# A change to a kernel

A Trainium2 kernel in raw Bass. Each change is traced through the code before it is run; then its result is given, and at the end why.

## The inputs

From the reference program:

~~~python
kernel_name = 'mk_xattn_ffn_d2_seqx_r4_2a03cb'
~~~

The reference program's inputs, by name, type and shape:

~~~text
x: float32 [4, 512, 512]
ctx_2048: float32 [4, 1024, 512]
mask_BxS2_bk0: bool [4, 1024]
L0_xattn_decay: float32 []
L0_xattn_W_in: float32 [512, 512]
L0_xattn_b_in: float32 [512]
L0_xattn_W_out: float32 [512, 512]
L0_xattn_b_out: float32 [512]
L0_xattn_gamma: float32 [512]
L0_xattn_beta: float32 [512]
L0_ffn_SU_ug: float32 [512]
L0_ffn_SU_dp: float32 [2048]
L0_ffn_Wscale_ug: float32 [4096]
L0_ffn_Wscale_dp: float32 [512]
L0_ffn_W_up: float32 [2048, 512]
L0_ffn_W_gate: float32 [2048, 512]
L0_ffn_W_down: float32 [512, 2048]
L1_ffn_gate_kernel: float32 [512, 32]
L1_ffn_gate_proj: float32 [32, 512, 192]
L1_ffn_up_proj: float32 [32, 512, 192]
L1_ffn_down_proj: float32 [32, 192, 512]
~~~

## The kernel

This version passes the check below. Parts that the changes do not touch are left out, as marked.

~~~python
from contextlib import ExitStack
import numpy as np
import concourse.bass as bass
from concourse import mybir
F32 = mybir.dt.float32
F16 = mybir.dt.float16
U8 = mybir.dt.uint8
I32 = mybir.dt.int32
ALU = mybir.AluOpType
ACT = mybir.ActivationFunctionType
AXX = mybir.AxisListType.X
P = 128
B, S, D, T2 = 4, 512, 512, 1024
KC = D // P
TT = S // P
NT = B * TT
INTER = 2048
FC = INTER // P
NE, M, TOPK = 32, 192, 8
ML = M - P
GU = 2 * M
EW = KC * GU + 2 * D
EH = EW // 2
EL = KC * GU + D
E16 = EW + EL
NTOK = B * S
NTILE = NTOK * TOPK // P + NE
TABLE = NTILE + 8
LIST = NTOK // P
TW = D + NE
U = 8
PU = 2 * U
AHEAD = U - 3
V = 4
NEWTON = 13
MAGIC = 0x5F3759DF
KEYC = T2 // P
EPS = 1e-5
W_S = 256.0
U_S = 32.0
N_S = 32.0
H_S = 64.0
C_S = 64.0
P_S = 1024.0
E_S = 64.0
C_BIN, C_SUG, C_SDP, C_WU, C_WG, C_DEC = 0, KC, 2 * KC, 2 * KC + FC, 2 * KC + 2 * FC, 2 * KC + 3 * FC
NCOL = C_DEC + 1
Q_ROUND = {0: 4, 1: 5, 2: 6, 3: 8}
R_ROUND = {0: 7, 1: 9, 2: 10, 3: 11}
CHOOSE = (None, 3, 3, 2)
def half_keys(n):
    return slice(n * T2 // 2, (n + 1) * T2 // 2)
def copied_before(q):
    return KC * (q + min(q, B))
# ... lines 55 to 70 left out
def wait(eng, sem, value):
    if isinstance(value, int) and value <= 0:
        return
    eng.wait_ge(sem, value)
def wait_apart(eng, sem, value, passed):
    eng.wait_ge(sem, value)
    eng.sem_inc(passed, 1)
def build(nc, a_x, a_ctxT, a_ctx, a_mask, a_winT, a_woutT, a_cols, a_rows, a_wug, a_wdT,
          a_gk, a_exp, a_ident, a_had, a_tri, d_exp, d_list, d_tok, a_out):
    ctx = ExitStack()
    with ctx:
        def sb(name, shape, dt):
            return ctx.enter_context(nc.sbuf_tensor(name, shape, dt))
        def sem(name):
            return ctx.enter_context(nc.semaphore(name))
        X = sb("X", [P, NT * D], F32)
        HT = sb("HT", [P, 8192], F32)
        Z = sb("Z", [P, TT, D], F32)
        SUMM = sb("SUMM", [P, B, D], F32)
        ROWS = sb("ROWS", [P, 4, D], F32)
        COLS = sb("COLS", [P, NCOL], F32)
        BIG = sb("BIG", [P, 24576], F32)
        EX = sb("EX", [P, 3072], F32)
# ... lines 94 to 98 left out
        SG = sb("SG", [P, 2, FC], F32)
# ... lines 100 to 106 left out
        gkl = sb("gkl", [P, KC, NE], F16)
        tri = sb("tri", [P, 4, P], F16)
        RT = sb("RT", [P, 4, TT, NE], F32)
        G = sb("G", [P, 2, TT, NE], F32)
        SEL = sb("SEL", [P, TT, NE], F16)
        SELS = sb("SELS", [P, NE], F16)
        M8 = sb("M8", [P, TT, 8], F32)
        RS = sb("RS", [P, 2, TT], F32)
        RI = sb("RI", [P, 3, TT * NE], I32)
        RP = sb("RP", [P, TT * NE], F32)
        EOFF = sb("EOFF", [P, TT, NE], F32)
        POS = sb("POS", [P, 2, TT, 8], I32)
        IDS = sb("IDS", [P, NT], I32)
        IDC = sb("IDC", [P, 2, TT], I32)
        TROW = sb("TROW", [P, TABLE], F32)
        first = sb("first", [1, 16], F32)
        PS = ctx.enter_context(nc.psum_tensor("PS", [P, 8, 512], F32))
        def f16(t, start, shape):
            n = int(np.prod(shape)) // 2
            v = t[:, start:start + n].bitcast(F16)
            if len(shape) == 2:
                return v.rearrange("p (a b) -> p a b", a=shape[0])
            return v
        def f32(t, start, shape):
            v = t[:, start:start + int(np.prod(shape))]
            if len(shape) == 2:
                return v.rearrange("p (a b) -> p a b", a=shape[0])
            return v
# ... lines 135 to 141 left out
        WA = [f32(X, TT * D, (FC, P)), f32(X, 2 * TT * D, (FC, P)), f32(HT, 2048, (FC, P))]
        WB = f32(X, 3 * TT * D, (FC, P))
# ... lines 144 to 151 left out
        def had_hi(b, k):
            return hid[:, bass.ds((b % 2) * (2 * KC * S) + k * S, S)]
        def had_lo(b, k):
            return hid[:, bass.ds((b % 2) * (2 * KC * S) + (KC + k) * S, S)]
        Z16 = Z[:, :, :].bitcast(F16)
        uh = [Z16[:, :, k * 2 * P:k * 2 * P + P] for k in range(KC)]
        ul = [Z16[:, :, k * 2 * P + P:(k + 1) * 2 * P] for k in range(KC)]
        gs = [EX[:, i * 512:(i + 1) * 512] for i in range(2)]
# ... lines 160 to 172 left out
        pr = EX[:, 1024:2048]
        pTh = f16(EX, 2048, (KEYC, P))
        pTl = f16(EX, 2560, (KEYC, P))
        spare_rows = BIG[:, 23552:23552 + NE * LIST].bitcast(I32)
        est = [HT[:, 4096 + i * EH:4096 + (i + 1) * EH] for i in range(2)]
        eoh = f16(HT, 4096 + 2 * EH, (EH,))
        eol = f16(HT, 4096 + 2 * EH + EH // 2, (EH,))
        rh = f16(SUMM[:, :, :].rearrange("p b d -> p (b d)"), 0, (KC, S))
        rl = f16(SUMM[:, :, :].rearrange("p b d -> p (b d)"), KC * S // 2, (KC, S))
        we = f16(BIG, 0, (2 * E16,))
        o = E16
        xg = [BIG[:, o + i * TW:o + (i + 1) * TW] for i in range(U)]
        o += U * TW
        yt = [BIG[:, o + i * D:o + (i + 1) * D] for i in range(V)]
        o += V * D
        xh = [f16(BIG, o + i * D // 2, (KC, P)) for i in range(2)]
# ... lines 189 to 193 left out
        o += 4 * P
        eah = [f16(BIG, o + i * P, (2 * P,)) for i in range(2)]
        eal = [f16(BIG, o + (2 + i) * P, (2 * P,)) for i in range(2)]
        zrow = BIG[:, o + 4 * P:o + 4 * P + TW]
        o = [0]
        def ex(n, dt=F32, p=P):
            v = EX[0:p, o[0]:o[0] + n]
            o[0] += n
            return v if dt is F32 else v.bitcast(dt)
        IDX = ex(NE * LIST + 1, I32)
        TCMP = ex(TABLE // 2, F16)
        CE = ex(1)
        CI = ex(2, I32)
        CH = ex(1, F16)
        TWK = ex(4 * TABLE, p=1).rearrange("p (a t) -> p a t", a=4)
        TAB = ex(5 * TABLE, I32, p=1).rearrange("p (a t) -> p a t", a=5)
        TCUM = ex(NE, I32, p=1)
        GIX = ex(U, I32)
        def xt(tile):
            return X[:, bass.ds(tile * D, D)]
        s_const, s_rows, s_wio, s_x, s_gk, s_mask, s_out = (sem(n) for n in (
# ... lines 215 to 229 left out
        s_z, s_h = sem("mixer_ln_step"), sem("normalised")
# ... lines 231 to 236 left out
        s_passed, s_ppassed, s_spassed = sem("wait_passed"), sem("pool_wait_passed"), sem("sync_wait_passed")
        s_bias, s_val = sem("bias_ready"), sem("valid_ready")
        s_cth, s_ctl, s_cnh, s_cnl = (sem(n) for n in ("keys_hi", "keys_lo", "values_hi", "values_lo"))
# ... lines 240 to 243 left out
        s_gkh, s_gkl, s_rc0 = sem("router_hi"), sem("router_lo"), sem("router_consts")
        s_lg, s_L, s_m8, s_mr, s_sel, s_dif, s_rex, s_gx, s_gs, s_grc, s_G = (sem(n) for n in (
            "logits_product", "logits_ready", "top8_ready", "top8_replaced", "selection_ready", "logits_minus_max",
            "router_exp", "selected_exp", "selected_sum", "selected_inverse", "routing_weights_ready"))
        s_rkp, s_rk, s_ro, s_pos, s_idc, s_ss = (sem(n) for n in (
            "rank_product", "rank_copied", "place_step", "places_ready", "batch_ids_ready", "selected_so_far"))
        s_ids = [sem(f"ids_listed{i}") for i in range(2)]
        s_idu = sem("places_used")
        s_lst, s_zst, s_gst, s_res, s_zr, s_spare, s_idx = (sem(n) for n in (
            "lists_cleared", "tokens_stored", "routing_weights_stored", "residual_stored", "zero_row_ready",
            "spare_rows_cleared", "lists_landed"))
        s_tp, s_tq, s_tab = sem("table_product"), sem("table_step"), sem("tables_ready")
        s_wl = sem("expert_landed")
        s_gi = sem("tile_rows_ready")
        s_xg = [sem(f"tile_gathered{i}") for i in range(U)]
        s_add = [sem(f"tile_added{i}") for i in range(V)]
        s_xt, s_xh, s_xl, s_ug, s_es, s_ea, s_at, s_ah2, s_al2, s_ed, s_y = (sem(n) for n in (
# ... lines 261 to 264 left out
        def _(sp):
# ... lines 266 to 274 left out
            sp.dma_start(ROWS[:, :, :], a_rows).then_inc(s_rows, 16)
            sp.dma_start(ident[:, :], a_ident).then_inc(s_rows, 16)
            sp.dma_start(had[:, :, :], a_had).then_inc(s_rows, 16)
            sp.dma_start(tri[:, :, :], a_tri).then_inc(s_rows, 16)
            sp.wait_ge(s_rc0, 1)
            sp.dma_start(d_list.rearrange("(p c) a -> p (c a)", p=P), spare_rows).then_inc(s_lst, 16)
            sp.dma_start(gk[:, :, :], a_gk.rearrange("(k p) e -> p k e", p=P)).then_inc(s_gk, 16)
            sp.wait_ge(s_wd[2], 16)
            for c in range(FC // 2):
# ... lines 284 to 318 left out
            def load_keys(b):
                sp.wait_ge(s_ctl, b + 1)
                sp.dma_start(cTst, a_ctxT[b].rearrange("(k p) t -> p k t", p=P)).then_inc(s_cT, 16)
            def load_values(b):
                if b:
                    sp.wait_ge(s_cnl, b)
                sp.dma_start(cNst, a_ctx[b].rearrange("(c p) d -> p c d", p=P)).then_inc(s_cN, 16)
            def store_routed(b):
                rows = d_tok[b * S:(b + 1) * S, :].rearrange("(t p) w -> p t w", p=P)
                sp.wait_ge(s_h, TT * (R_ROUND[b] + 1))
                sp.dma_start(rows[:, :, 0:D], Z[:, :, :]).then_inc(s_zst, 16)
                sp.wait_ge(s_G, b + 1)
                sp.dma_start(rows[:, :, D:TW], G[:, b % 2, :, :]).then_inc(s_gst, 16)
            sp.wait_ge(s_dn, B * FC)
            load_values(0)
            sp.wait_ge(s_eo, 1 + 64 * NE)
            load_keys(1)
            load_values(1)
            load_keys(2)
            load_values(2)
            store_routed(0)
            load_keys(3)
            load_values(3)
            store_routed(1)
            store_routed(2)
            for b in range(B):
                sp.wait_ge(s_xr, TT * (b + 1))
                sp.dma_start(a_out[b * S:(b + 1) * S, :].rearrange("(t p) d -> p t d", p=P),
                             X[:, b * TT * D:(b + 1) * TT * D].rearrange("p (t d) -> p t d", d=D)).then_inc(s_res, 16)
            store_routed(3)
            def load_expert(e, h):
                src = d_exp[bass.ds(e, 1), :, :].rearrange("a p w -> p (a w)")
                sp.dma_start(we[:, h * E16:(h + 1) * E16], src).then_inc(s_wl, 16)
            load_expert(0, 0)
            sp.wait_ge(s_wl, 16)
            load_expert(1, 1)
            sp.wait_ge(s_zr, 1)
            sp.dma_start(d_tok[NTOK:NTOK + P, :], zrow).then_inc(s_spare, 16)
            sp.dma_start(a_out[NTOK:NTOK + P, :], zrow[:, 0:D]).then_inc(s_spare, 16)
            for i in range(2):
                sp.wait_ge(s_ids[i], B // 2 * 16 * TT * TOPK)
            sp.dma_start(IDX[:, 0:NE * LIST], d_list.rearrange("(p c) a -> p (c a)", p=P)).then_inc(s_idx, 16)
            sp.wait_ge(s_tab, 1)
            with sp.Fori(1, NE // 2) as i:
                for h in range(2):
                    wait_apart(sp, s_wl, i * 32 + 16 * h, s_spassed)
                    done = sp.value_load(TCUM[0:1, bass.ds(i * 2 + (h - 2), 1)], min_val=1, max_val=NTILE + 1)
                    sp.wait_ge(s_ed, done)
                    load_expert(i * 2 + h, h)
            for w in range(V):
                sp.wait_ge(s_add[w], 16 + 16 * (NTILE // V))
        @block.gpsimd
        def _(pool):
            pool.iota(spare_rows, pattern=[[0, NE * LIST]], base=NTOK, channel_multiplier=1).then_inc(s_rc0, 1)
            pool.iota(IDS[:, :], pattern=[[P, NT]], base=0, channel_multiplier=1).then_inc(s_rc0, 1)
            pool.iota(EOFF[:, :, :], pattern=[[0, TT], [LIST, NE]], base=1, channel_multiplier=0,
                      allow_small_or_imprecise_dtypes=True).then_inc(s_rc0, 1)
            pool.memset(SELS[:, :], 0.0).then_inc(s_ss, 1)
            pool.iota(TROW[:, :], pattern=[[1, TABLE]], base=0, channel_multiplier=0,
                      allow_small_or_imprecise_dtypes=True).then_inc(s_rc0, 1)
            for w in range(V):
                pool.dma_start(first[:, 4 * w:4 * w + 4], a_x[0:1, 4 * w:4 * w + 4]).then_inc(s_add[w], 16)
            pool.sem_inc(s_idu, 1)
            pool.sem_inc(s_eo, 1)
            pool.sem_inc(s_ed, 1)
            def load_slice(s):
                pool.dma_start(WA[s % 3], a_wdT[:, s * P:(s + 1) * P].rearrange("(c p) d -> p c d", p=P))\
                    .then_inc(s_wd[s % 3], 16)
# ... lines 387 to 389 left out
            for s in range(4):
                pool.wait_ge(s_wd[s % 3], 16 * (s // 3 + 1))
                src, dst = WA[s % 3], WB
                for n, h in enumerate((1, 2)):
# ... lines 394 to 397 left out
                    pool.tensor_tensor(q[:, :, 0, :], i[:, :, 0, :], i[:, :, 1, :], ALU.add).then_inc(s_fly, 1)
                    pool.tensor_tensor(q[:, :, 1, :], i[:, :, 0, :], i[:, :, 1, :], ALU.subtract).then_inc(s_fly, 1)
                    src, dst = dst, src
                if s == 2:
                    pool.wait_ge(s_sl, 1)
                    load_slice(3)
            pool.wait_ge(s_lst, 16)
            with pool.Fori(0, B // 2) as it:
                for j in range(2):
                    wait_apart(pool, s_pos, it * 2 + (j + 1), s_ppassed)
                    for t in range(TT):
                        for c in range(TOPK):
                            pool.indirect_dma_start(d_list, bass.IndirectOffsetOnAxis(ap=POS[:, j, t, c:c + 1], axis=0),
                                                    IDC[:, j, t:t + 1], None).then_inc(s_ids[j], 16)
                for j in range(2):
                    pool.wait_ge(s_ids[j], it * (16 * TT * TOPK) + 16 * TT * TOPK)
                pool.sem_inc(s_idu, 1)
            pool.wait_ge(s_idx, 16)
            pool.wait_ge(s_tab, 1)
            pool.wait_ge(s_zst, 16 * B)
            pool.wait_ge(s_gst, 16 * B)
            pool.wait_ge(s_res, 16 * B)
            pool.wait_ge(s_spare, 32)
            def gather(t, u, n):
                col = pool.value_load(TAB[0:1, 3, bass.ds(t, 1)], min_val=0, max_val=NE * LIST)
                if n is not None:
                    pool.wait_ge(s_add[u % V], n * 16 + 16)
                pool.tensor_copy(GIX[:, u:u + 1], IDX[:, bass.ds(col, 1)]).then_inc(s_gi, 1)
                wait_apart(pool, s_gi, t + 1, s_ppassed)
                pool.indirect_dma_start(xg[u], None, d_tok, bass.IndirectOffsetOnAxis(ap=GIX[:, u:u + 1], axis=0))\
                    .then_inc(s_xg[u], 16)
            def add(t, u):
                first = pool.value_load(TAB[0:1, 4, bass.ds(t, 1)], min_val=0, max_val=NTILE - 1)
                for w in range(V):
                    pool.wait_ge(s_add[w], ((first + (V - 1 - w)) // V) * 16 + 16)
                wait_apart(pool, s_y, t + 1, s_ppassed)
                pool.indirect_dma_start(a_out, bass.IndirectOffsetOnAxis(ap=GIX[:, u:u + 1], axis=0), yt[u % V], None,
                                        compute_op=ALU.add).then_inc(s_add[u % V], 16)
            for t in range(AHEAD):
                gather(t, t, None)
            for u in range(U):
                gather(u + AHEAD, (u + AHEAD) % U, (u + AHEAD - U) // V + 1 if u + AHEAD >= U else None)
                add(u, u)
            with pool.Fori(1, NTILE // U) as it:
                for u in range(U):
                    t = it * U + u
                    gather(t + AHEAD, (u + AHEAD) % U, it * (U // V) + (u + AHEAD - U) // V + 1)
                    add(t, u)
        @block.scalar
        def _(act):
            act.wait_ge(s_const, 16)
            act.activation(sm[:, 0:1], COLS[:, C_DEC:C_DEC + 1], ACT.Sigmoid).then_inc(s_dec, 1)
            def fold_split_hi(s):
                act.wait_ge(s_fly, 4 * (s + 1))
                wait(act, s_w2p, 4 * s)
                act.activation(Sh, WA[s % 3], ACT.Copy, scale=W_S).then_inc(s_sh, 1)
            def fold_hi(s):
                act.wait_ge(s_w2p, 4 * s + 4)
                act.activation(w2h[:, :, s * P:(s + 1) * P], PS[:, 4:8, :].rearrange("p g (c n) -> p (g c) n", n=P), ACT.Copy,
                               scale=1.0 / N_S).then_inc(s_w2h, 1)
            def ffn_weights_hi(first, last):
                for c in range(first, last):
                    act.wait_ge(s_ws[c], 16)
                    if c >= 4:
                        act.wait_ge(s_wul, c - 1)
                    act.activation(wug[:, c, 0:KC * 512], wst[c].rearrange("p k f -> p (k f)"), ACT.Copy, scale=W_S)\
                        .then_inc(s_wuh, 1)
# ... lines 465 to 470 left out
            def chunk_hi(b, k):
                transposed_hi(b * 4 + (k + 1), uh[k], 2 + k % 2, COLS[:, C_SUG + k:C_SUG + k + 1])
# ... lines 473 to 481 left out
            def split_half(e, h):
                act.wait_ge(s_est[h], e * 16 + 16)
                act.wait_ge(s_eo, e * 64 + (1 + 32 * h))
                act.activation(eoh, est[h], ACT.Copy, scale=E_S).then_inc(s_eh, 1)
# ... lines 486 to 495 left out
                        split_half(b * (FC // 2) + i, p)
            fold_split_hi(0)
            act.wait_ge(s_summ, B)
            act.wait_ge(s_lst, 16)
            fold_hi(0)
            fold_split_hi(1)
            ffn_weights_hi(0, 2)
# ... lines 503 to 518 left out
            def round_hi(q, k, dst, bank):
                transposed_hi(q * 4 + (k + 1), dst, bank, H_S)
# ... lines 521 to 601 left out
            def tile_hi(t, p):
                landed = act.value_load(TAB[0:1, 1, bass.ds(t, 1)], min_val=16, max_val=16 * NE)
                act.wait_ge(s_wl, landed)
                act.wait_ge(s_xt, t + 1)
                act.activation(xh[p], PS[:, p, :].rearrange("p (k n) -> p k n", n=P), ACT.Copy, scale=H_S).then_inc(s_xh, 1)
            def tile_silu(t, p):
                act.wait_ge(s_ug, t + 1)
                act.activation(eg[p], PS[:, 2 + p, 0:M], ACT.Silu, scale=1.0 / (H_S * E_S)).then_inc(s_es, 1)
            def hidden_hi(t, p):
                act.wait_ge(s_at, t + 1)
                act.activation(eah[p], PS[:, 4, 0:2 * P], ACT.Copy).then_inc(s_ah2, 1)
            act.wait_ge(s_tab, 1)
            tile_hi(0, 0)
            tile_hi(1, 1)
            tile_silu(0, 0)
            with act.Fori(0, NTILE // U) as it:
                for u in range(U):
                    t = it * U + u
                    tile_hi(t + 2, u % 2)
                    hidden_hi(t, u % 2)
                    tile_silu(t + 1, (u + 1) % 2)
        @block.vector
        def _(dve):
            v = nc.vector
            v.memset(ones, 1.0).then_inc(s_pre, 1)
# ... lines 627 to 723 left out
            def ln_apply(b, dst, used):
                normalise(used, b * TT, nw[:, 2, :], dst)
            def summ(b):
                return SUMM[:, :, :].rearrange("p b d -> p (b d)")[:, bass.ds(b * D, D)]
# ... lines 728 to 741 left out
            def split_half(e, h):
                dve.wait_ge(s_eh, e * 2 + (h + 1))
                if h == 0:
                    v.scalar_tensor_tensor(eol, est[0], E_S, eoh, ALU.mult, ALU.subtract).then_inc(s_el, 1)
                else:
                    nl = EL - EH
                    v.scalar_tensor_tensor(eol[:, 0:nl], est[1][:, 0:nl], E_S, eoh[:, 0:nl], ALU.mult, ALU.subtract)\
                        .then_inc(s_el2, 1)
                    dve.wait_ge(s_el2, e + 1)
                    v.scalar_tensor_tensor(eoh[ML:P, nl:EH], est[1][ML:P, nl:EH], E_S, eoh[ML:P, nl:EH],
                                           ALU.mult, ALU.subtract).then_inc(s_el, 1)
# ... lines 753 to 827 left out
            def round_lo(q, k, hi, lo, bank):
                dve.wait_ge(s_thi, copied_before(q) + k + 1)
                v.scalar_tensor_tensor(lo, PS[:, bank, :], H_S, hi, ALU.mult, ALU.subtract).then_inc(s_tlo, 1)
# ... lines 831 to 879 left out
            def choose(b):
# ... lines 881 to 897 left out
                dve.wait_ge(s_gx, b + 1)
                v.reduce_sum(RS[:, 0, :], RT[:, 1, :, :], AXX).then_inc(s_gs, 1)
                dve.wait_ge(s_gs, b + 1)
                v.reciprocal(RS[:, 1, :], RS[:, 0, :]).then_inc(s_grc, 1)
                dve.wait_ge(s_grc, b + 1)
                wait(dve, s_gst, 16 * (b - 1))
                v.scalar_tensor_tensor(G[:, j, :, :], RT[:, 1, :, :], 1.0 / E_S,
                                       RS[:, 1, :].unsqueeze(2).to_broadcast([P, TT, NE]), ALU.mult, ALU.mult).then_inc(s_G, 1)
            def place(b):
                steps, j = b * (6 + TT), b % 2
                dve.wait_ge(s_rkp, b + 1)
                v.tensor_copy(RI[:, 0, :], PS[:, 7, 0:TT * NE]).then_inc(s_rk, 1)
                dve.wait_ge(s_rk, b + 1)
                v.tensor_scalar(RI[:, 1, :], RI[:, 0, :], P - 1, 9, ALU.bitwise_and, ALU.logical_shift_left).then_inc(s_ro, 1)
                v.tensor_scalar(RI[:, 2, :], RI[:, 0, :], 7, None, ALU.logical_shift_right).then_inc(s_ro, 1)
                dve.wait_ge(s_ro, steps + 2)
                v.tensor_tensor(RP[:, :], RI[:, 1, :], RI[:, 2, :], ALU.add).then_inc(s_ro, 1)
                dve.wait_ge(s_ro, steps + 3)
                v.tensor_tensor(RP[:, :], RP[:, :], EOFF[:, :, :].rearrange("p t e -> p (t e)"), ALU.add).then_inc(s_ro, 1)
                dve.wait_ge(s_ro, steps + 4)
                v.tensor_tensor(RP[:, :], RP[:, :], SEL[:, :, :].rearrange("p t e -> p (t e)"), ALU.mult).then_inc(s_ro, 1)
                wait_apart(dve, s_ro, steps + 5, s_passed)
                for t in range(TT):
                    v.max(M8[:, t, :], RP[:, t * NE:(t + 1) * NE]).then_inc(s_ro, 1)
                dve.wait_ge(s_idu, b // 2 + 1)
                v.tensor_copy(IDC[:, j, :], IDS[:, bass.ds(b * TT, TT)]).then_inc(s_idc, 1)
                dve.wait_ge(s_idc, b + 1)
                dve.wait_ge(s_ro, steps + (5 + TT))
                v.tensor_scalar(POS[:, j, :, :], M8[:, :, :], -1.0, None, ALU.add).then_inc(s_pos, 1)
                v.reduce_sum(RT[:, 0, 0, :], SEL[:, :, :].rearrange("p t e -> p e t"), AXX).then_inc(s_ro, 1)
                dve.wait_ge(s_ro, steps + (6 + TT))
                v.tensor_tensor(SELS[:, :], SELS[:, :], RT[:, 0, 0, :], ALU.add).then_inc(s_ss, 1)
            dve.wait_ge(s_rc0, 4)
            dve.wait_ge(s_gkh, 1)
            v.scalar_tensor_tensor(gkl[:, :, :], gk[:, :, :], E_S, gkh[:, :, :], ALU.mult, ALU.subtract).then_inc(s_gkl, 1)
            def side_ln(b, slot, apply):
                if slot == 0 and b:
                    if apply:
                        wait(dve, s_zst, 16 * (b - 1))
                        ln_apply(b - 1, Z, (R_ROUND[b - 2] if b > 1 else Q_ROUND[0]) + 1)
                    else:
                        dve.wait_ge(s_xr, b * TT)
                        ln_scale(R_ROUND[b - 1], b - 1)
                if slot == 0 and b == 0:
                    if apply:
                        ln_apply(1, ROWS, 0)
                    else:
                        ln_scale(Q_ROUND[1], 1)
                if slot == (1 if b else 3) and b + 2 < B:
                    if apply:
                        ln_apply(b + 2, ROWS, Q_ROUND[b + 1] + 1)
                    else:
                        ln_scale(Q_ROUND[b + 2], b + 2)
# ... lines 951 to 994 left out
                round_lo(R_ROUND[B - 1], k, rh[:, k, :], rl[:, k, :], k)
            choose(B - 1)
            place(B - 1)
            v.memset(zrow, 0.0).then_inc(s_zr, 1)
            v.tensor_scalar(IDX[:, NE * LIST:NE * LIST + 1], IDS[:, 0:1], NTOK, None, ALU.add).then_inc(s_zr, 1)
            dve.wait_ge(s_tp, 1)
            v.tensor_scalar(CI[0:NE, 0:1], PS[0:NE, 0, 0:1], P - 1.0, None, ALU.add).then_inc(s_tq, 1)
            dve.wait_ge(s_tq, 1)
            v.tensor_scalar(CI[0:NE, 1:2], CI[0:NE, 0:1], 7, None, ALU.logical_shift_right).then_inc(s_tq, 1)
            dve.wait_ge(s_tq, 2)
            v.tensor_copy(CH[0:NE, 0:1], CI[0:NE, 1:2]).then_inc(s_tq, 1)
            dve.wait_ge(s_tp, 2)
# ... lines 1007 to 1012 left out
            trow = TROW[0:1, :]
            v.tensor_scalar(TAB[:, 0, :], erow, NE - 1.0, None, ALU.min).then_inc(s_tq, 1)
            v.tensor_scalar(TAB[:, 1, :], erow, NE - 1.0, 1.0, ALU.min, ALU.add).then_inc(s_tq, 1)
            v.scalar_tensor_tensor(TWK[:, 0, :], erow, float(LIST), trow, ALU.mult, ALU.add).then_inc(s_tq, 1)
            v.tensor_tensor(TWK[:, 2, :], trow, start, ALU.subtract).then_inc(s_tq, 1)
            v.tensor_scalar(TCUM[:, :], PS[0:1, 2, 2 * TABLE:2 * TABLE + NE], 1.0, None, ALU.add).then_inc(s_tq, 1)
            dve.wait_ge(s_tq, 10)
            v.tensor_scalar(TAB[:, 2, :], TAB[:, 0, :], 1, None, ALU.bitwise_and).then_inc(s_tq, 1)
            v.tensor_scalar(TAB[:, 1, :], TAB[:, 1, :], 16, None, ALU.mult).then_inc(s_tq, 1)
            v.tensor_tensor(TWK[:, 1, :], TWK[:, 0, :], start, ALU.subtract).then_inc(s_tq, 1)
            v.scalar_tensor_tensor(TWK[:, 3, :], erow, float(NE), TWK[:, 2, :], ALU.is_ge, ALU.mult).then_inc(s_tq, 1)
            dve.wait_ge(s_tq, 15)
            v.tensor_scalar(TAB[:, 2, :], TAB[:, 2, :], E16, None, ALU.mult).then_inc(s_tq, 1)
            v.tensor_scalar(TAB[:, 3, :], TWK[:, 1, :], float(NE * LIST), None, ALU.min).then_inc(s_tq, 1)
            v.tensor_tensor(TAB[:, 4, :], TWK[:, 3, :], start, ALU.add).then_inc(s_tq, 1)
            dve.wait_ge(s_tq, 18)
            dve.wait_ge(s_zr, 2)
            dve.sem_inc(s_tab, 1)
            def tile_lo(t, p):
                dve.wait_ge(s_xh, t + 1)
                v.scalar_tensor_tensor(xl[p], PS[:, p, :].rearrange("p (k n) -> p k n", n=P), H_S, xh[p],
                                       ALU.mult, ALU.subtract).then_inc(s_xl, 1)
# ... lines 1035 to 1058 left out
        def _(pe):
# ... lines 1060 to 1198 left out
            def rank(b):
                pe.wait_ge(s_sel, b + 1)
                pe.wait_ge(s_ss, b + 1)
                for t in range(TT):
                    out = PS[:, 7, t * NE:(t + 1) * NE]
                    mm(out, tri[:, 0, :], SEL[:, t, :], start=True, stop=False)
                    for before in range(t):
                        mm(out, tri[:, 2, :], SEL[:, before, :], start=False, stop=False)
                    last = mm(out, tri[:, 2, :], SELS[:, :], start=False, stop=True)
                last.then_inc(s_rkp, 1)
# ... lines 1209 to 1248 left out
            rank(B - 1)
            pe.wait_ge(s_ss, B + 1)
            mm(PS[0:NE, 0, 0:1], SELS[:, :], tri[:, 2, 0:1], start=True, stop=True).then_inc(s_tp, 1)
            pe.wait_ge(s_tq, 3)
            mm(PS[0:NE, 1, 0:1], tri[0:NE, 1, 0:NE], CH[0:NE, 0:1], start=True, stop=True).then_inc(s_tp, 1)
            pe.wait_ge(s_tq, 6)
            mm(PS[0:1, 2, 0:TABLE], tri[0:NE, 2, 0:1], TCMP[0:NE, :], start=True, stop=True)
            mm(PS[0:1, 2, TABLE:2 * TABLE], CH[0:NE, 0:1], TCMP[0:NE, :], start=True, stop=True)
# ... lines 1257 to 1264 left out
            def weights_at(t):
                return pe.value_load(TAB[0:1, 2, bass.ds(t, 1)], min_val=0, max_val=E16)
# ... lines 1267 to 1300 left out
def kernel(x, ctx_2048, mask_BxS2_bk0, L0_xattn_decay, L0_xattn_W_in, L0_xattn_b_in, L0_xattn_W_out,
# ... lines 1302 to 1307 left out
    def column(v):
        return np.reshape(np.asarray(v), (-1, P)).T
# ... lines 1310 to 1313 left out
    rows = asc(np.broadcast_to(np.stack([np.asarray(L0_xattn_gamma), np.asarray(L0_xattn_beta),
                                         np.asarray(L0_xattn_b_out), np.asarray(L0_ffn_Wscale_dp)])[None], (P, 4, D)))
# ... lines 1316 to 1322 left out
    before = np.triu(np.ones((P, P)))
# ... lines 1324 to 1343 left out
    nc = bacc.Bacc("TRN2", target_bir_lowering=False, num_devices=1)
    args = [nc.dram_tensor(f"in_{n}", a.shape, mybir.dt.from_np(a.dtype), kind="ExternalInput").ap() for n, a in arrays.items()]
    split = nc.dram_tensor("split_experts", (NE, P, E16), F16, kind="Internal").ap()
    lists = nc.dram_tensor("token_lists", (P * NE * LIST, 1), I32, kind="Internal").ap()
    table = nc.dram_tensor("token_table", (NTOK + P, TW), F32, kind="Internal").ap()
    out = nc.dram_tensor("out", (NTOK + P, D), F32, kind="ExternalOutput").ap()
    build(nc, *args, split, lists, table, out)
    r = run_bass_kernel_spmd(nc, [{f"in_{n}": a for n, a in arrays.items()}], core_ids=[0])
    return np.reshape(r.results[0]["out"][:NTOK], xin.shape)
~~~

## The check

Each version is built for the chip and then run in the instruction-level simulator with its race detector on. The run must end, and the outputs must be finite and agree with the reference within bounds. A version can fail by a data race, a semaphore race, a deadlock, NaN or inf, wrong values, a read of memory that it has not written, or a refusal by the build. The simulator fills memory that was never written with NaN and refuses most reads of bytes that still belong to an earlier tile. The race detector takes semaphore waits and drains, with what follows from them, as order. Queue order serves between TensorE's matmuls and transposes, except in the row-tile case below; on another engine it does not order a compute instruction's write after an earlier compute instruction's read, whatever the distance. It also counts as data races, when nothing orders them, two engines on one PSUM bank and 32-partition quadrant, reads included; two matmuls from different row tiles of one tiling mode into one bank and quadrant; and two Pool instructions in which different Q7 cores both read or both write the same 16 partitions, the cores being counted from each operand's start partition. A wait on an engine's compute instruction covers its earlier compute instructions. Most reads of SBUF or PSUM bytes last written under another tensor's name are refused, padding included.

## Change 1, to the kernel above

~~~diff
--- before.py
+++ after.py
@@ -26,11 +26,14 @@
 NTOK = B * S
 NTILE = NTOK * TOPK // P + NE
 TABLE = NTILE + 8
-LIST = NTOK // P
-TW = D + NE
+LIST = NTOK // P + 1
+RW = 560
+C_G, C_ID = D, D + NE
+CAP = NTOK + P
+SPARES = 4
 U = 8
 PU = 2 * U
-AHEAD = U - 3
+LEAD = 4
 V = 4
 NEWTON = 13
 MAGIC = 0x5F3759DF
@@ -76,7 +79,7 @@
     eng.wait_ge(sem, value)
     eng.sem_inc(passed, 1)
 def build(nc, a_x, a_ctxT, a_ctx, a_mask, a_winT, a_woutT, a_cols, a_rows, a_wug, a_wdT,
-          a_gk, a_exp, a_ident, a_had, a_tri, d_exp, d_list, d_tok, a_out):
+          a_gk, a_exp, a_ident, a_had, a_tri, d_exp, d_row, a_out):
     ctx = ExitStack()
     with ctx:
         def sb(name, shape, dt):
@@ -85,7 +88,8 @@
             return ctx.enter_context(nc.semaphore(name))
         X = sb("X", [P, NT * D], F32)
         HT = sb("HT", [P, 8192], F32)
-        Z = sb("Z", [P, TT, D], F32)
+        ZR = sb("Z", [P, TT, RW], F32)
+        Z = ZR[:, :, 0:D]
         SUMM = sb("SUMM", [P, B, D], F32)
         ROWS = sb("ROWS", [P, 4, D], F32)
         COLS = sb("COLS", [P, NCOL], F32)
@@ -107,17 +111,14 @@
         gkl = sb("gkl", [P, KC, NE], F16)
         tri = sb("tri", [P, 4, P], F16)
         RT = sb("RT", [P, 4, TT, NE], F32)
-        G = sb("G", [P, 2, TT, NE], F32)
         SEL = sb("SEL", [P, TT, NE], F16)
         SELS = sb("SELS", [P, NE], F16)
         M8 = sb("M8", [P, TT, 8], F32)
         RS = sb("RS", [P, 2, TT], F32)
-        RI = sb("RI", [P, 3, TT * NE], I32)
         RP = sb("RP", [P, TT * NE], F32)
         EOFF = sb("EOFF", [P, TT, NE], F32)
         POS = sb("POS", [P, 2, TT, 8], I32)
         IDS = sb("IDS", [P, NT], I32)
-        IDC = sb("IDC", [P, 2, TT], I32)
         TROW = sb("TROW", [P, TABLE], F32)
         first = sb("first", [1, 16], F32)
         PS = ctx.enter_context(nc.psum_tensor("PS", [P, 8, 512], F32))
@@ -153,7 +154,7 @@
             return hid[:, bass.ds((b % 2) * (2 * KC * S) + k * S, S)]
         def had_lo(b, k):
             return hid[:, bass.ds((b % 2) * (2 * KC * S) + (KC + k) * S, S)]
-        Z16 = Z[:, :, :].bitcast(F16)
+        Z16 = ZR[:, :, :].bitcast(F16)
         uh = [Z16[:, :, k * 2 * P:k * 2 * P + P] for k in range(KC)]
         ul = [Z16[:, :, k * 2 * P + P:(k + 1) * 2 * P] for k in range(KC)]
         gs = [EX[:, i * 512:(i + 1) * 512] for i in range(2)]
@@ -173,7 +174,6 @@
         pr = EX[:, 1024:2048]
         pTh = f16(EX, 2048, (KEYC, P))
         pTl = f16(EX, 2560, (KEYC, P))
-        spare_rows = BIG[:, 23552:23552 + NE * LIST].bitcast(I32)
         est = [HT[:, 4096 + i * EH:4096 + (i + 1) * EH] for i in range(2)]
         eoh = f16(HT, 4096 + 2 * EH, (EH,))
         eol = f16(HT, 4096 + 2 * EH + EH // 2, (EH,))
@@ -181,8 +181,9 @@
         rl = f16(SUMM[:, :, :].rearrange("p b d -> p (b d)"), KC * S // 2, (KC, S))
         we = f16(BIG, 0, (2 * E16,))
         o = E16
-        xg = [BIG[:, o + i * TW:o + (i + 1) * TW] for i in range(U)]
-        o += U * TW
+        xg = [BIG[:, o + i * RW:o + (i + 1) * RW] for i in range(U)]
+        ids = [row[:, C_ID:C_ID + 1].bitcast(I32) for row in xg]
+        o += U * RW
         yt = [BIG[:, o + i * D:o + (i + 1) * D] for i in range(V)]
         o += V * D
         xh = [f16(BIG, o + i * D // 2, (KC, P)) for i in range(2)]
@@ -194,13 +195,12 @@
         o += 4 * P
         eah = [f16(BIG, o + i * P, (2 * P,)) for i in range(2)]
         eal = [f16(BIG, o + (2 + i) * P, (2 * P,)) for i in range(2)]
-        zrow = BIG[:, o + 4 * P:o + 4 * P + TW]
+        PADS = f32(BIG, 16384, (1 + SPARES, RW))
         o = [0]
         def ex(n, dt=F32, p=P):
             v = EX[0:p, o[0]:o[0] + n]
             o[0] += n
             return v if dt is F32 else v.bitcast(dt)
-        IDX = ex(NE * LIST + 1, I32)
         TCMP = ex(TABLE // 2, F16)
         CE = ex(1)
         CI = ex(2, I32)
@@ -208,7 +208,8 @@
         TWK = ex(4 * TABLE, p=1).rearrange("p (a t) -> p a t", a=4)
         TAB = ex(5 * TABLE, I32, p=1).rearrange("p (a t) -> p a t", a=5)
         TCUM = ex(NE, I32, p=1)
-        GIX = ex(U, I32)
+        TODD = ex(TABLE, I32, p=1)
+        TPAD = ex(NE, I32, p=1)
         def xt(tile):
             return X[:, bass.ds(tile * D, D)]
         s_const, s_rows, s_wio, s_x, s_gk, s_mask, s_out = (sem(n) for n in (
@@ -247,14 +248,11 @@
             "router_exp", "selected_exp", "selected_sum", "selected_inverse", "routing_weights_ready"))
         s_rkp, s_rk, s_ro, s_pos, s_idc, s_ss = (sem(n) for n in (
             "rank_product", "rank_copied", "place_step", "places_ready", "batch_ids_ready", "selected_so_far"))
-        s_ids = [sem(f"ids_listed{i}") for i in range(2)]
-        s_idu = sem("places_used")
-        s_lst, s_zst, s_gst, s_res, s_zr, s_spare, s_idx = (sem(n) for n in (
-            "lists_cleared", "tokens_stored", "routing_weights_stored", "residual_stored", "zero_row_ready",
-            "spare_rows_cleared", "lists_landed"))
+        s_ids = [sem(f"rows_sorted{i}") for i in range(2)]
+        s_rs = sem("places_selected")
+        s_pd, s_spare, s_pad, s_res = (sem(n) for n in ("pads_step", "spare_rows_stored", "expert_padded", "residual_stored"))
         s_tp, s_tq, s_tab = sem("table_product"), sem("table_step"), sem("tables_ready")
         s_wl = sem("expert_landed")
-        s_gi = sem("tile_rows_ready")
         s_xg = [sem(f"tile_gathered{i}") for i in range(U)]
         s_add = [sem(f"tile_added{i}") for i in range(V)]
         s_xt, s_xh, s_xl, s_ug, s_es, s_ea, s_at, s_ah2, s_al2, s_ed, s_y = (sem(n) for n in (
@@ -276,8 +274,6 @@
             sp.dma_start(ident[:, :], a_ident).then_inc(s_rows, 16)
             sp.dma_start(had[:, :, :], a_had).then_inc(s_rows, 16)
             sp.dma_start(tri[:, :, :], a_tri).then_inc(s_rows, 16)
-            sp.wait_ge(s_rc0, 1)
-            sp.dma_start(d_list.rearrange("(p c) a -> p (c a)", p=P), spare_rows).then_inc(s_lst, 16)
             sp.dma_start(gk[:, :, :], a_gk.rearrange("(k p) e -> p k e", p=P)).then_inc(s_gk, 16)
             sp.wait_ge(s_wd[2], 16)
             for c in range(FC // 2):
@@ -323,12 +319,6 @@
                 if b:
                     sp.wait_ge(s_cnl, b)
                 sp.dma_start(cNst, a_ctx[b].rearrange("(c p) d -> p c d", p=P)).then_inc(s_cN, 16)
-            def store_routed(b):
-                rows = d_tok[b * S:(b + 1) * S, :].rearrange("(t p) w -> p t w", p=P)
-                sp.wait_ge(s_h, TT * (R_ROUND[b] + 1))
-                sp.dma_start(rows[:, :, 0:D], Z[:, :, :]).then_inc(s_zst, 16)
-                sp.wait_ge(s_G, b + 1)
-                sp.dma_start(rows[:, :, D:TW], G[:, b % 2, :, :]).then_inc(s_gst, 16)
             sp.wait_ge(s_dn, B * FC)
             load_values(0)
             sp.wait_ge(s_eo, 1 + 64 * NE)
@@ -336,31 +326,33 @@
             load_values(1)
             load_keys(2)
             load_values(2)
-            store_routed(0)
             load_keys(3)
             load_values(3)
-            store_routed(1)
-            store_routed(2)
             for b in range(B):
                 sp.wait_ge(s_xr, TT * (b + 1))
                 sp.dma_start(a_out[b * S:(b + 1) * S, :].rearrange("(t p) d -> p t d", p=P),
                              X[:, b * TT * D:(b + 1) * TT * D].rearrange("p (t d) -> p t d", d=D)).then_inc(s_res, 16)
-            store_routed(3)
+                if b == 2:
+                    sp.wait_ge(s_pd, 2)
+                    sp.dma_start(d_row[NE * CAP:NE * CAP + SPARES * P, :].rearrange("(k p) w -> p k w", p=P), PADS[:, 1:, :])\
+                        .then_inc(s_spare, 16)
             def load_expert(e, h):
                 src = d_exp[bass.ds(e, 1), :, :].rearrange("a p w -> p (a w)")
                 sp.dma_start(we[:, h * E16:(h + 1) * E16], src).then_inc(s_wl, 16)
+            def pad_expert(e, before):
+                if not isinstance(before, int) or before:
+                    wait_apart(sp, s_pad, before, s_spassed)
+                row = sp.value_load(TPAD[0:1, bass.ds(e, 1)], min_val=0, max_val=NE * CAP - P)
+                sp.dma_start(d_row[bass.ds(row, P), :], PADS[:, 0, :]).then_inc(s_pad, 16)
             load_expert(0, 0)
             sp.wait_ge(s_wl, 16)
             load_expert(1, 1)
-            sp.wait_ge(s_zr, 1)
-            sp.dma_start(d_tok[NTOK:NTOK + P, :], zrow).then_inc(s_spare, 16)
-            sp.dma_start(a_out[NTOK:NTOK + P, :], zrow[:, 0:D]).then_inc(s_spare, 16)
-            for i in range(2):
-                sp.wait_ge(s_ids[i], B // 2 * 16 * TT * TOPK)
-            sp.dma_start(IDX[:, 0:NE * LIST], d_list.rearrange("(p c) a -> p (c a)", p=P)).then_inc(s_idx, 16)
             sp.wait_ge(s_tab, 1)
+            pad_expert(0, 0)
+            pad_expert(1, 16)
             with sp.Fori(1, NE // 2) as i:
                 for h in range(2):
+                    pad_expert(i * 2 + h, i * 32 + 16 * h)
                     wait_apart(sp, s_wl, i * 32 + 16 * h, s_spassed)
                     done = sp.value_load(TCUM[0:1, bass.ds(i * 2 + (h - 2), 1)], min_val=1, max_val=NTILE + 1)
                     sp.wait_ge(s_ed, done)
@@ -369,16 +361,15 @@
                 sp.wait_ge(s_add[w], 16 + 16 * (NTILE // V))
         @block.gpsimd
         def _(pool):
-            pool.iota(spare_rows, pattern=[[0, NE * LIST]], base=NTOK, channel_multiplier=1).then_inc(s_rc0, 1)
             pool.iota(IDS[:, :], pattern=[[P, NT]], base=0, channel_multiplier=1).then_inc(s_rc0, 1)
-            pool.iota(EOFF[:, :, :], pattern=[[0, TT], [LIST, NE]], base=1, channel_multiplier=0,
+            pool.iota(EOFF[:, :, :], pattern=[[0, TT], [CAP, NE]], base=1, channel_multiplier=0,
                       allow_small_or_imprecise_dtypes=True).then_inc(s_rc0, 1)
             pool.memset(SELS[:, :], 0.0).then_inc(s_ss, 1)
+            pool.memset(ZR[:, :, C_ID + 1:RW], 0.0).then_inc(s_rc0, 1)
             pool.iota(TROW[:, :], pattern=[[1, TABLE]], base=0, channel_multiplier=0,
                       allow_small_or_imprecise_dtypes=True).then_inc(s_rc0, 1)
             for w in range(V):
                 pool.dma_start(first[:, 4 * w:4 * w + 4], a_x[0:1, 4 * w:4 * w + 4]).then_inc(s_add[w], 16)
-            pool.sem_inc(s_idu, 1)
             pool.sem_inc(s_eo, 1)
             pool.sem_inc(s_ed, 1)
             def load_slice(s):
@@ -401,48 +392,36 @@
                 if s == 2:
                     pool.wait_ge(s_sl, 1)
                     load_slice(3)
-            pool.wait_ge(s_lst, 16)
-            with pool.Fori(0, B // 2) as it:
-                for j in range(2):
-                    wait_apart(pool, s_pos, it * 2 + (j + 1), s_ppassed)
-                    for t in range(TT):
-                        for c in range(TOPK):
-                            pool.indirect_dma_start(d_list, bass.IndirectOffsetOnAxis(ap=POS[:, j, t, c:c + 1], axis=0),
-                                                    IDC[:, j, t:t + 1], None).then_inc(s_ids[j], 16)
-                for j in range(2):
-                    pool.wait_ge(s_ids[j], it * (16 * TT * TOPK) + 16 * TT * TOPK)
-                pool.sem_inc(s_idu, 1)
-            pool.wait_ge(s_idx, 16)
+            pool.wait_ge(s_rc0, 4)
+            def scatter_rows(b):
+                pool.wait_ge(s_pos, b + 1)
+                for t in range(TT):
+                    for c in range(TOPK):
+                        pool.indirect_dma_start(d_row, bass.IndirectOffsetOnAxis(ap=POS[:, b % 2, t, c:c + 1], axis=0),
+                                                ZR[:, t, :], None).then_inc(s_ids[b % 2], 16)
+            scatter_rows(0)
+            scatter_rows(1)
+            pool.wait_ge(s_cnl, B)
+            pool.memset(PADS[:, :, :], 0.0).then_inc(s_pd, 1)
+            pool.wait_ge(s_pd, 1)
+            pool.iota(PADS[:, :, C_ID].bitcast(I32), pattern=[[P, 1 + SPARES]], base=NTOK, channel_multiplier=1).then_inc(s_pd, 1)
+            scatter_rows(2)
+            scatter_rows(3)
             pool.wait_ge(s_tab, 1)
-            pool.wait_ge(s_zst, 16 * B)
-            pool.wait_ge(s_gst, 16 * B)
             pool.wait_ge(s_res, 16 * B)
-            pool.wait_ge(s_spare, 32)
-            def gather(t, u, n):
-                col = pool.value_load(TAB[0:1, 3, bass.ds(t, 1)], min_val=0, max_val=NE * LIST)
-                if n is not None:
-                    pool.wait_ge(s_add[u % V], n * 16 + 16)
-                pool.tensor_copy(GIX[:, u:u + 1], IDX[:, bass.ds(col, 1)]).then_inc(s_gi, 1)
-                wait_apart(pool, s_gi, t + 1, s_ppassed)
-                pool.indirect_dma_start(xg[u], None, d_tok, bass.IndirectOffsetOnAxis(ap=GIX[:, u:u + 1], axis=0))\
-                    .then_inc(s_xg[u], 16)
-            def add(t, u):
-                first = pool.value_load(TAB[0:1, 4, bass.ds(t, 1)], min_val=0, max_val=NTILE - 1)
+            pool.sem_inc(s_y, V)
+            def expert_start(t):
+                return pool.value_load(TAB[0:1, 4, bass.ds(t, 1)], min_val=0, max_val=NTILE - 1)
+            def add(t, u, first):
                 for w in range(V):
                     pool.wait_ge(s_add[w], ((first + (V - 1 - w)) // V) * 16 + 16)
-                wait_apart(pool, s_y, t + 1, s_ppassed)
-                pool.indirect_dma_start(a_out, bass.IndirectOffsetOnAxis(ap=GIX[:, u:u + 1], axis=0), yt[u % V], None,
+                wait_apart(pool, s_y, t + (1 + V), s_ppassed)
+                pool.indirect_dma_start(a_out, bass.IndirectOffsetOnAxis(ap=ids[u % U], axis=0), yt[u % V], None,
                                         compute_op=ALU.add).then_inc(s_add[u % V], 16)
-            for t in range(AHEAD):
-                gather(t, t, None)
-            for u in range(U):
-                gather(u + AHEAD, (u + AHEAD) % U, (u + AHEAD - U) // V + 1 if u + AHEAD >= U else None)
-                add(u, u)
-            with pool.Fori(1, NTILE // U) as it:
+            with pool.Fori(0, NTILE // U) as it:
                 for u in range(U):
                     t = it * U + u
-                    gather(t + AHEAD, (u + AHEAD) % U, it * (U // V) + (u + AHEAD - U) // V + 1)
-                    add(t, u)
+                    add(t, u, expert_start(t))
         @block.scalar
         def _(act):
             act.wait_ge(s_const, 16)
@@ -496,7 +475,6 @@
                         split_half(b * (FC // 2) + i, p)
             fold_split_hi(0)
             act.wait_ge(s_summ, B)
-            act.wait_ge(s_lst, 16)
             fold_hi(0)
             fold_split_hi(1)
             ffn_weights_hi(0, 2)
@@ -610,16 +588,30 @@
             def hidden_hi(t, p):
                 act.wait_ge(s_at, t + 1)
                 act.activation(eah[p], PS[:, 4, 0:2 * P], ACT.Copy).then_inc(s_ah2, 1)
+            def load_tile(t, u, n):
+                row = act.value_load(TAB[0:1, 3, bass.ds(t, 1)], min_val=0, max_val=NE * CAP + (SPARES - 1) * P)
+                padded = act.value_load(TAB[0:1, 1, bass.ds(t, 1)], min_val=16, max_val=16 * NE)
+                act.wait_ge(s_pad, padded)
+                act.wait_ge(s_add[u % V], n * 16 + 16)
+                act.dma_start(xg[u], d_row[bass.ds(row, P), :]).then_inc(s_xg[u], 16)
             act.wait_ge(s_tab, 1)
+            for j in range(2):
+                act.wait_ge(s_ids[j], B // 2 * 16 * TT * TOPK)
+            act.wait_ge(s_spare, 16)
+            for t in range(LEAD):
+                load_tile(t, t, 0)
             tile_hi(0, 0)
             tile_hi(1, 1)
             tile_silu(0, 0)
             with act.Fori(0, NTILE // U) as it:
                 for u in range(U):
                     t = it * U + u
+                    load_tile(t + LEAD, (u + LEAD) % U, it * (U // V) + (u + LEAD - U) // V + 1)
                     tile_hi(t + 2, u % 2)
                     hidden_hi(t, u % 2)
                     tile_silu(t + 1, (u + 1) % 2)
+            for u in range(LEAD):
+                act.wait_ge(s_xg[u], (NTILE // U) * 16 + 16)
         @block.vector
         def _(dve):
             v = nc.vector
@@ -900,32 +892,27 @@
                 dve.wait_ge(s_gs, b + 1)
                 v.reciprocal(RS[:, 1, :], RS[:, 0, :]).then_inc(s_grc, 1)
                 dve.wait_ge(s_grc, b + 1)
-                wait(dve, s_gst, 16 * (b - 1))
-                v.scalar_tensor_tensor(G[:, j, :, :], RT[:, 1, :, :], 1.0 / E_S,
+                v.scalar_tensor_tensor(ZR[:, :, C_G:C_G + NE], RT[:, 1, :, :], 1.0 / E_S,
                                        RS[:, 1, :].unsqueeze(2).to_broadcast([P, TT, NE]), ALU.mult, ALU.mult).then_inc(s_G, 1)
             def place(b):
-                steps, j = b * (6 + TT), b % 2
+                steps, j = b * (1 + TT), b % 2
                 dve.wait_ge(s_rkp, b + 1)
-                v.tensor_copy(RI[:, 0, :], PS[:, 7, 0:TT * NE]).then_inc(s_rk, 1)
-                dve.wait_ge(s_rk, b + 1)
-                v.tensor_scalar(RI[:, 1, :], RI[:, 0, :], P - 1, 9, ALU.bitwise_and, ALU.logical_shift_left).then_inc(s_ro, 1)
-                v.tensor_scalar(RI[:, 2, :], RI[:, 0, :], 7, None, ALU.logical_shift_right).then_inc(s_ro, 1)
-                dve.wait_ge(s_ro, steps + 2)
-                v.tensor_tensor(RP[:, :], RI[:, 1, :], RI[:, 2, :], ALU.add).then_inc(s_ro, 1)
-                dve.wait_ge(s_ro, steps + 3)
-                v.tensor_tensor(RP[:, :], RP[:, :], EOFF[:, :, :].rearrange("p t e -> p (t e)"), ALU.add).then_inc(s_ro, 1)
-                dve.wait_ge(s_ro, steps + 4)
-                v.tensor_tensor(RP[:, :], RP[:, :], SEL[:, :, :].rearrange("p t e -> p (t e)"), ALU.mult).then_inc(s_ro, 1)
-                wait_apart(dve, s_ro, steps + 5, s_passed)
+                v.tensor_tensor(RP[:, :], PS[:, 7, 0:TT * NE], EOFF[:, :, :].rearrange("p t e -> p (t e)"), ALU.add)\
+                    .then_inc(s_rk, 1)
+                v.tensor_copy(ZR[:, :, C_ID].bitcast(I32), IDS[:, b * TT:(b + 1) * TT]).then_inc(s_idc, 1)
+                wait_apart(dve, s_rk, b + 1, s_passed)
+                v.tensor_tensor(RP[:, :], RP[:, :], SEL[:, :, :].rearrange("p t e -> p (t e)"), ALU.mult).then_inc(s_rs, 1)
+                wait_apart(dve, s_rs, b + 1, s_passed)
                 for t in range(TT):
                     v.max(M8[:, t, :], RP[:, t * NE:(t + 1) * NE]).then_inc(s_ro, 1)
-                dve.wait_ge(s_idu, b // 2 + 1)
-                v.tensor_copy(IDC[:, j, :], IDS[:, bass.ds(b * TT, TT)]).then_inc(s_idc, 1)
                 dve.wait_ge(s_idc, b + 1)
-                dve.wait_ge(s_ro, steps + (5 + TT))
+                dve.wait_ge(s_G, b + 1)
+                dve.wait_ge(s_ro, steps + TT)
+                if b > 1:
+                    dve.wait_ge(s_ids[j], 16 * TT * TOPK * (b // 2))
                 v.tensor_scalar(POS[:, j, :, :], M8[:, :, :], -1.0, None, ALU.add).then_inc(s_pos, 1)
                 v.reduce_sum(RT[:, 0, 0, :], SEL[:, :, :].rearrange("p t e -> p e t"), AXX).then_inc(s_ro, 1)
-                dve.wait_ge(s_ro, steps + (6 + TT))
+                dve.wait_ge(s_ro, steps + (1 + TT))
                 v.tensor_tensor(SELS[:, :], SELS[:, :], RT[:, 0, 0, :], ALU.add).then_inc(s_ss, 1)
             dve.wait_ge(s_rc0, 4)
             dve.wait_ge(s_gkh, 1)
@@ -933,7 +920,8 @@
             def side_ln(b, slot, apply):
                 if slot == 0 and b:
                     if apply:
-                        wait(dve, s_zst, 16 * (b - 1))
+                        for i in range(2):
+                            wait(dve, s_ids[i], 16 * TT * TOPK * ((b - i) // 2))
                         ln_apply(b - 1, Z, (R_ROUND[b - 2] if b > 1 else Q_ROUND[0]) + 1)
                     else:
                         dve.wait_ge(s_xr, b * TT)
@@ -995,8 +983,6 @@
                 round_lo(R_ROUND[B - 1], k, rh[:, k, :], rl[:, k, :], k)
             choose(B - 1)
             place(B - 1)
-            v.memset(zrow, 0.0).then_inc(s_zr, 1)
-            v.tensor_scalar(IDX[:, NE * LIST:NE * LIST + 1], IDS[:, 0:1], NTOK, None, ALU.add).then_inc(s_zr, 1)
             dve.wait_ge(s_tp, 1)
             v.tensor_scalar(CI[0:NE, 0:1], PS[0:NE, 0, 0:1], P - 1.0, None, ALU.add).then_inc(s_tq, 1)
             dve.wait_ge(s_tq, 1)
@@ -1014,19 +1000,26 @@
             v.tensor_scalar(TAB[:, 0, :], erow, NE - 1.0, None, ALU.min).then_inc(s_tq, 1)
             v.tensor_scalar(TAB[:, 1, :], erow, NE - 1.0, 1.0, ALU.min, ALU.add).then_inc(s_tq, 1)
             v.scalar_tensor_tensor(TWK[:, 0, :], erow, float(LIST), trow, ALU.mult, ALU.add).then_inc(s_tq, 1)
-            v.tensor_tensor(TWK[:, 2, :], trow, start, ALU.subtract).then_inc(s_tq, 1)
+            v.scalar_tensor_tensor(TWK[:, 2, :], trow, 1.0 - SPARES, start, ALU.add, ALU.subtract).then_inc(s_tq, 1)
             v.tensor_scalar(TCUM[:, :], PS[0:1, 2, 2 * TABLE:2 * TABLE + NE], 1.0, None, ALU.add).then_inc(s_tq, 1)
-            dve.wait_ge(s_tq, 10)
+            v.scalar_tensor_tensor(TPAD[:, :], PS[0:1, 3, 0:NE], -1.0, EOFF[0:1, 0, :], ALU.add, ALU.add).then_inc(s_tq, 1)
+            dve.wait_ge(s_tq, 11)
             v.tensor_scalar(TAB[:, 2, :], TAB[:, 0, :], 1, None, ALU.bitwise_and).then_inc(s_tq, 1)
             v.tensor_scalar(TAB[:, 1, :], TAB[:, 1, :], 16, None, ALU.mult).then_inc(s_tq, 1)
             v.tensor_tensor(TWK[:, 1, :], TWK[:, 0, :], start, ALU.subtract).then_inc(s_tq, 1)
             v.scalar_tensor_tensor(TWK[:, 3, :], erow, float(NE), TWK[:, 2, :], ALU.is_ge, ALU.mult).then_inc(s_tq, 1)
-            dve.wait_ge(s_tq, 15)
+            dve.wait_ge(s_tq, 16)
             v.tensor_scalar(TAB[:, 2, :], TAB[:, 2, :], E16, None, ALU.mult).then_inc(s_tq, 1)
             v.tensor_scalar(TAB[:, 3, :], TWK[:, 1, :], float(NE * LIST), None, ALU.min).then_inc(s_tq, 1)
+            v.tensor_scalar(TODD[:, :], TWK[:, 1, :], -float(NE * LIST), 0.0, ALU.add, ALU.max).then_inc(s_tq, 1)
             v.tensor_tensor(TAB[:, 4, :], TWK[:, 3, :], start, ALU.add).then_inc(s_tq, 1)
-            dve.wait_ge(s_tq, 18)
-            dve.wait_ge(s_zr, 2)
+            dve.wait_ge(s_tq, 20)
+            v.tensor_scalar(TODD[:, :], TODD[:, :], SPARES - 1, None, ALU.bitwise_and).then_inc(s_tq, 1)
+            dve.wait_ge(s_tq, 21)
+            v.tensor_tensor(TAB[:, 3, :], TAB[:, 3, :], TODD[:, :], ALU.add).then_inc(s_tq, 1)
+            dve.wait_ge(s_tq, 22)
+            v.tensor_scalar(TAB[:, 3, :], TAB[:, 3, :], P, None, ALU.mult).then_inc(s_tq, 1)
+            dve.wait_ge(s_tq, 23)
             dve.sem_inc(s_tab, 1)
             def tile_lo(t, p):
                 dve.wait_ge(s_xh, t + 1)
@@ -1249,6 +1242,7 @@
             rank(B - 1)
             pe.wait_ge(s_ss, B + 1)
             mm(PS[0:NE, 0, 0:1], SELS[:, :], tri[:, 2, 0:1], start=True, stop=True).then_inc(s_tp, 1)
+            mm(PS[0:1, 3, 0:NE], tri[:, 2, 0:1], SELS[:, :], start=True, stop=True)
             pe.wait_ge(s_tq, 3)
             mm(PS[0:NE, 1, 0:1], tri[0:NE, 1, 0:NE], CH[0:NE, 0:1], start=True, stop=True).then_inc(s_tp, 1)
             pe.wait_ge(s_tq, 6)
@@ -1344,9 +1338,8 @@
     nc = bacc.Bacc("TRN2", target_bir_lowering=False, num_devices=1)
     args = [nc.dram_tensor(f"in_{n}", a.shape, mybir.dt.from_np(a.dtype), kind="ExternalInput").ap() for n, a in arrays.items()]
     split = nc.dram_tensor("split_experts", (NE, P, E16), F16, kind="Internal").ap()
-    lists = nc.dram_tensor("token_lists", (P * NE * LIST, 1), I32, kind="Internal").ap()
-    table = nc.dram_tensor("token_table", (NTOK + P, TW), F32, kind="Internal").ap()
-    out = nc.dram_tensor("out", (NTOK + P, D), F32, kind="ExternalOutput").ap()
-    build(nc, *args, split, lists, table, out)
+    rows_by_expert = nc.dram_tensor("rows_by_expert", (NE * CAP + SPARES * P, RW), F32, kind="Internal").ap()
+    out = nc.dram_tensor("out", (NTOK + (1 + SPARES) * P, D), F32, kind="ExternalOutput").ap()
+    build(nc, *args, split, rows_by_expert, out)
     r = run_bass_kernel_spmd(nc, [{f"in_{n}": a for n, a in arrays.items()}], core_ids=[0])
     return np.reshape(r.results[0]["out"][:NTOK], xin.shape)
~~~

### Trace

1. Hunks in order.
 - Constants: `LIST` 16 to 17, `RW = 560`, `C_G = 512`, `C_ID = 544`, `CAP = 2176`, `SPARES = 4`, `LEAD = 4`.
 - `Z` becomes a view of `ZR [P, 4, 560]`. `G`, `RI`, `IDC`, `IDX`, `GIX`, `spare_rows` and `zrow` go. `PADS`, `TODD` and `TPAD` come.
 - Semaphores: `s_idu`, `s_lst`, `s_zst`, `s_gst`, `s_zr`, `s_idx`, `s_gi` go; `s_rs`, `s_pd`, `s_pad` come.
 - SP: the routed stores, list load and clears of spare rows go; spare rows of `d_row` and `pad_expert` come.
 - Pool: whole rows are scattered by expert, `PADS` is filled, gathers go, `add` waits for `t + (1 + V)`.
 - ACT: `load_tile` reads 128 rows at a register offset.
 - DVE: weights and ids go into `ZR`; `place` is shorter; the tables have new steps.
 - PE: one matmul into bank 3.
 - Host: `out` has 2048 + 640 rows.

2. Space. `Z` grows by 4·48·4 = 768 bytes, while `G` alone frees 1024 and `RI` 1536. `PADS` occupies BIG 16384..19184. The expert layout starts at E16 = 4608, `xg` ends at 9088, `yt` at 11136 and `xh` at 11648. The rest is partly left out. The EX views total 84+1+2+1+672+840+32+168+32 = 1832 of 3072.

3. Are all bytes of `ZR` written before a scatter? Columns 0..511 come from `ln_apply`, 512..543 from the `choose` write, 544 from the id copy, and 545..559 from `pool.memset(ZR[:, :, C_ID + 1:RW], 0.0)`. `s_pos` follows waits on `s_G` and `s_idc`, and Pool waits `s_rc0` 4 (IDS, EOFF, memset, TROW). `uh` and `ul` use f16 columns 0..1023, so they do not reach the tail. Closed.

4. Is `ZR` overwritten while a scatter reads it? Each batch adds 16·4·8 = 512 to its `s_ids`. At b=1 both waits are 0. At b=2 the waits are 512 and 0, covering batch 0. At b=3 they are 512 and 512. At b=4 they would be 1024 and 512, covering batches 0, 1 and 2. No later batch on the same semaphore has been placed at those points, so full counts identify the DMAs. `POS[:, j]` is guarded in `place` by 512 at b=2 and b=3.

5. Places. RP is rank + 1 + e·2176, at most 69632, exact in fp32. The multiply by `SEL` leaves eight positive values and `M8 - 1` gives the row. Ranks differ within an expert, so destinations are unique. `s_ro` gets 4 + 1 per batch, matching `b * (1 + TT)`. RP rewriting is covered by the previous `s_ro` wait. Bank 7 is read by the instruction that raises `s_rk`, keeping its count.

6. Tables. Six `s_tq` steps precede the group. The group adds six, making 12; wait 11 leaves out only `TPAD`. Four more make 16, four make 20, then 21, 22, 23. Every wait agrees. `TAB[3]` is (17e + t - start)·128 for an expert tile, and (544 + odd)·128 ≤ 70016 for a spare one, equal to `max_val`. `TPAD` is count + 2176e, at most `NE * CAP - P`. Its two tensor inputs are one PSUM and one SBUF operand, which is legal. The bank 3 matmul follows `s_ss` B+1, past DVE's round 3 reads, and PE completes in order before the later `s_tp`.

7. Are tile rows complete? Scatter writes rows below count; a pad writes count..count+127. These are disjoint, and the last tile ends inside the pad. ACT waits 1024 on both `s_ids`, the expert's `s_pad`, and `s_spare` 16. SP serialises pads: e=1 after 16, e=2 after 32, e=31 after 496. Table entries never ask for more than 512. No unwritten row of `d_row` is read.

8. Slots. `load_tile(t + 4)` reuses the slot of t-4. At it=0,u=0 the wait is 16; at u=4 it is 32, tile 0's add; at it=19,u=7 it is 640, tile 155's add. Final `s_xg` values for slots 0..3 are 21·16, matching 20 + 1 loads. Tile 163 is inside TABLE = 168.

9. Can pads stall ACT? Pad E follows `load_expert(E-1)`, which needs expert E-3 finished. ACT asks for E's first tile T at step T-4, so experts E-2 and E-1 need four tiles together. The mean load is 16384/32 = 512 tokens, four tiles each, so a stall needs strong skew. The inputs are not shown; this remains a small risk.

10. `pool.sem_inc(s_y, V)` precedes Pool's waits, so wait t+5 still needs t+1 tile increments. Other waits on `s_y`, if any, are in lines left out and are not guessed at.

11. Add order. Expert tiles wait for all adds before `start`. Spare tiles have `first` = t-3, so the add of t-4, on the same spare rows, is finished. Ids are unique in each tile: pads use 2048+p, spares 2048+128k+p.

12. What do the adds meet in `a_out`? The residual stores cover rows 0..2047, and `s_res` 64 is awaited. The removed block had `sp.dma_start(a_out[NTOK:NTOK + P, :], zrow[:, 0:D])`. Is there a replacement? The only DMA from `PADS[:, 1:, :]` goes to `d_row`, and pad 0 goes to `d_row` as well. Rows 2048..2687 of `out` have no plain writer. Yet ids in `PADS` start at `base=NTOK`, and `compute_op=ALU.add` with these ids targets those rows.

13. Is this read certain? NTILE = 160 while full tiles number at most 128. The 32 extra are partial or spare; every partial tile has pad ids and every spare tile has only spare ids. An accumulating DMA reads its destination before writing, as the Trainium skill's DMA page states. The first such add therefore reads DRAM that the kernel never wrote, NaN in this simulator. Slicing `[:NTOK]` on the host hides the values but does not remove the read. Whether the runner clears an ExternalOutput beforehand is not shown.

14. PADS region: Pool waits `s_cnl` B before the memset. The aliases at BIG 16384 are left out, so no more can be said. The iota waits `s_pd` 1 after the memset, and SP waits `s_pd` 2.

15. Weighing. Ordering, counts and addresses close in the printed lines. The removed clearing of the spare rows of `a_out` is met on every schedule, at the first padded tile, and ranks above the skew stall. The forecast is a read of never-written memory by the accumulating DMA, tempered by the chance that output tensors start out zeroed.

Verdict before the run: it reads memory that it has not written, or goes out of bounds (chance of passing: 50 in 100).

### Result

The version passed the check. It also gave the right result on a Trainium2 chip.

## Why change 1 passed

A near version failed with a semaphore race:

~~~text
SemaphoreRace: The program ends on core 0 but no engine of the core is ordered after these semaphore increments. Wait for each on core 0 before the program ends (a plain Pool drain also waits for Pool's own DMAs):
  semaphore $221 tile_gathered2: Activation (I-2383) (incremented it to 336)
  semaphore $222 tile_gathered3: Activation (I-2438) (incremented it to 336)
~~~

From that version to this one:

~~~diff
--- before.py
+++ after.py
@@ -611,4 +611,6 @@
                     hidden_hi(t, u % 2)
                     tile_silu(t + 1, (u + 1) % 2)
+            for u in range(LEAD):
+                act.wait_ge(s_xg[u], (NTILE // U) * 16 + 16)
         @block.vector
         def _(dve):
~~~

The easiest break is at the end of the row loads, which move from Pool to ACT. In its last trips `load_tile(t + LEAD, ...)` loads tiles 160 to 163 into slots 0 to 3, the 21st load of each slot, so each `s_xg` ends at 21·16 = 336. `tile_hi(t + 2, ...)` reaches only tile 161, so likely the consumers wait for slots 0 and 1 and nothing waits for tiles 162 and 163.

The near version's message names exactly `tile_gathered2` and `tile_gathered3`, "incremented it to 336", by Activation. The two added lines, `for u in range(LEAD):` and `act.wait_ge(s_xg[u], (NTILE // U) * 16 + 16)`, wait for 20·16 + 16 = 336 on all four slots.

The rule comes from the message: some engine must be ordered after every DMA's increment before the program ends. It also says that a plain Pool drain covers Pool's own DMAs, which likely covered the earlier Pool gathers; ACT loads get no such cover.

The pad and spare tiles add into rows 2048 to 2687 of `out`, which nothing in the kernel writes. The run raised nothing there, and `[:NTOK]` drops those rows.

The trace in hindsight. The forecast was wrong. Step 13 failed. It called the accumulate's read of the spare rows of `a_out` certain to be "NaN in this simulator", while admitting that the initial state of an `ExternalOutput` was not shown. That unknown should have kept the missing clear of `a_out[NTOK:NTOK + P, :]` an open question. Step 12's facts hold: the passing version has no plain writer of those rows, and it ran clean in the simulator and gave the right result on the chip.

Step 8 counted 21·16 but stopped at "matching 20 + 1 loads". It did not ask who else waits for tiles 162 and 163, though `tile_hi(t + 2, ...)` against `t + LEAD` shows the gap of two, which the closing loop fills.

Step 11's "spares 2048+128k+p" holds with k from 1 to 4, since k = 0 is the pad block.

Step 9's stall needs experts E-2 and E-1 to have fewer than four tiles together; such inputs were not run.

To carry over. When prefetching DMAs move from Pool to another engine, count the loads past the last consumed tile and find the wait that covers each one before the program ends. Do not forecast a sure failure from accumulating DMAs into unwritten rows of a float32 output tensor when the host drops those rows.
